# A change to a kernel

A Trainium2 kernel in Tile. Each change is traced through the code before it is run; then its result is given, and at the end why.

## The inputs

From the reference program:

~~~python
kernel_name = 'mk_gnn_ffn_d1_gnn_r16_7a6314'
~~~

The reference program's inputs, by name, type and shape:

~~~text
x: float32 [3125, 256]
src: int32 [103125]
dst: int32 [103125]
L0_gnn_W1: float32 [256, 256]
L0_gnn_b1: float32 [256]
L0_gnn_W2: float32 [256, 256]
L0_gnn_b2: float32 [256]
L0_gnn_prelu_a: float32 []
L0_ffn_gate_w: float32 [256, 8]
L0_ffn_gate_b: float32 [8]
L0_ffn_W1: float32 [8, 256, 512]
L0_ffn_b1: float32 [8, 512]
L0_ffn_W2: float32 [8, 512, 256]
L0_ffn_b2: float32 [8, 256]
~~~

## The kernel

This version passes the check below. Parts that the changes do not touch are left out, as marked.

~~~python
from contextlib import ExitStack
import concourse.bass as bass
import concourse.tile as tile
from concourse import mybir
from concourse.masks import make_identity
from concourse._compat import with_exitstack
F32 = mybir.dt.float32
FR = mybir.dt.float32r
BF = mybir.dt.bfloat16
F16 = mybir.dt.float16
I32 = mybir.dt.int32
AF = mybir.ActivationFunctionType
# ... lines 13 to 20 left out
NT = 25
# ... lines 22 to 54 left out
):
# ... lines 56 to 61 left out
    NT = -(-N // P)
# ... lines 63 to 75 left out
    keep = ctx.enter_context(tc.tile_pool(name="keep", bufs=1))
# ... lines 77 to 89 left out
    acc = keep.tile([P, NT, D + 1], F32, name="acc")
# ... lines 91 to 97 left out
    ps_a = scat.enter_context(tc.tile_pool(name="ps_a", bufs=2, space=bass.MemoryType.PSUM))
# ... lines 99 to 194 left out
    before = []
    for g in range(NG):
# ... lines 197 to 211 left out
        now = []
        for c in range(G):
# ... lines 214 to 220 left out
            for o in now:
# ... lines 222 to 228 left out
            now.append(d)
        before = now
# ... lines 231 to 235 left out
    with tc.tile_pool(name="ablk", bufs=2) as ap_, tc.tile_pool(name="cw_", bufs=2) as cwk, tc.tile_pool(
        name="at", bufs=4
    ) as atp, tc.tile_pool(name="ps_t", bufs=2, space=bass.MemoryType.PSUM) as ps_t, tc.tile_pool(
# ... lines 239 to 241 left out
    ) as ps_p:
        TG = 4
        groups = [list(range(a, min(a + TG, NT))) for a in range(0, NT, TG)]
        def conv(layer):
            wd = D + 1 if layer == 0 else D
            for h in range(NT):
# ... lines 248 to 256 left out
                def turned(g):
# ... lines 258 to 260 left out
                    at = atp.tile([P, TG, P], F32, name="at")
                    nc.scalar.copy(at[:, : len(g), :], pt[:, : len(g), :])
                    return at
                pe = ps_e.tile([P, D + 1], F32, name="pe")
                nxt = turned(groups[0])
                for i, g in enumerate(groups):
                    at = nxt
                    if i + 1 < len(groups):
                        nxt = turned(groups[i + 1])
                    for j, n in enumerate(g):
                        nc.tensor.matmul(
                            pe[:, :wd], at[:, j, :], xw[:, n, :wd], start=(n == 0), stop=(n == NT - 1)
# ... lines 273 to 279 left out
                for n in range(NT):
# ... lines 281 to 284 left out
                    if h == 0:
                        nc.vector.tensor_copy(acc[:, n, :wd], po[:, :wd])
                    else:
                        nc.vector.tensor_tensor(acc[:, n, :wd], po[:, :wd], acc[:, n, :wd], op=ALU.add)
        conv(0)
        nc.vector.tensor_scalar(inv_n, acc[:, :, D], 1.0, None, op0=ALU.max)
# ... lines 291 to 294 left out
        for t in range(NT):
            u = cwk.tile([P, D], F32, name="u")
            nc.vector.scalar_tensor_tensor(
                u, acc[:, t, :D], inv_n[:, t : t + 1], gb[0], op0=ALU.mult, op1=ALU.add
# ... lines 299 to 313 left out
    def prepare(ts):
# ... lines 315 to 317 left out
        for j, t in enumerate(ts):
# ... lines 319 to 321 left out
            nc.vector.scalar_tensor_tensor(
                u, acc[:, t, :D], inv_n[:, t : t + 1], gb[1], op0=ALU.mult, op1=ALU.add
# ... lines 324 to 327 left out
            nc.vector.tensor_tensor(acc[:, t, :D], xt, o, op=ALU.add)
            xf = wk.tile([P, D], F32, name="xf")
            layernorm(xf, acc[:, t, :D], wk)
# ... lines 331 to 359 left out
        for j, t in enumerate(ts):
# ... lines 361 to 366 left out
            nc.vector.tensor_tensor(acc[:, t, :D], pb, acc[:, t, :D], op=ALU.add)
        return xfT, cw
    def experts(ts, xfT, cw):
        n = len(ts)
        w = n * P
        for e in range(E):
# ... lines 373 to 382 left out
            for j, t in enumerate(ts):
                py = ps_y.tile([P, D], F32, name="py")
# ... lines 385 to 389 left out
                nc.vector.scalar_tensor_tensor(
                    acc[:, t, :D], py, cw[:, j, e : e + 1], acc[:, t, :D], op0=ALU.mult, op1=ALU.add
                )
        for t in ts:
            r = rows_of(t)
            nc.sync.dma_start(out[t * P : t * P + r, :], acc[0:r, t, :D])
    blocks = [list(range(a, min(a + TB, NT))) for a in range(0, NT, TB)]
    ready = prepare(blocks[0])
    for i, ts in enumerate(blocks):
        now = ready
        if i + 1 < len(blocks):
            ready = prepare(blocks[i + 1])
        experts(ts, *now)
# ... lines 403 to 407 left out
def _main(ctx, tc, nc, a, out, seen):
    def pool(name, bufs, side="left", **kw):
        return tc.tile_pool(name=name, bufs=bufs, side=side, **kw)
    def apart(now, before, why):
        for o in before:
            tc.declare_no_dep(now.ins, o.ins, reason=why)
        before.append(now)
# ... lines 415 to 517 left out
    def norm_b(c):
        xt = xts.pop(c)
# ... lines 520 to 634 left out
    def advance(k):
        while mms and k:
            if next(mms[0], 0) == 0:
                mms.pop(0)
            else:
                k -= 1
    for b in range(13):
# ... lines 642 to 659 left out
        build(b, k2s.pop(b), step)
# ... lines 661 to 706 left out
    def to_nodes(c, steps):
        c0, w = CH[c]
        acc = [ps_a.tile([P, 512], F32, name=f"acc{k}") for k in range(2)]
        pd = ps_p.tile([P, 512], F32, name="pd", tag="pp")
        for g in range(5):
            ab, ar = ready.pop(g) if c == 0 and g in ready else spread(c0, w, g)
# ... lines 713 to 715 left out
            for q in range(5):
                t = 5 * g + q
                m = P if t < 24 else NR
                for k in range(2):
                    for j in range(2):
                        nc.tensor.matmul(acc[k][:, 0:w], efH[0:m, t, j, k * P : k * P + P], ar[0:m, q, 0:w],
                                         start=(t == 0 and j == 0), stop=(t == NT - 1 and j == 1))
            nc.tensor.matmul(pd[:, 0:w], ones, dp[:, 0:w], start=(g == 0), stop=(g == 4))
            if steps:
                steps.pop(0)()
# ... lines 726 to 730 left out
        for k in range(2):
            gf = wk2.tile([P, 512], F32, name="gf")
            nc.vector.tensor_tensor(gf[:, 0:w], acc[k][:, 0:w], drow[:, 0:w], op=ALU.mult)
# ... lines 734 to 792 left out
    for b in range(13):
        k = 2 if b < 12 else 1
        c0, w = 256 * b, 128 * k
        acc = [ps_a.tile([P, 512], F32, name=f"acc{q}") for q in range(k)]
        for n0 in (0, 10, 20):
# ... lines 798 to 805 left out
            for q in range(k):
                m = P if k == 2 else NR
                for n in range(nn):
                    for j in range(2):
                        v = slice(0, D) if j == 0 else slice(D + 2, W)
                        nc.tensor.matmul(acc[q][0:m, 0:D], ar[:, n, q * P : q * P + m], xw2[:, n0 + n, v],
                                         start=(n0 + n + j == 0), stop=(n0 + n == NT - 1 and j == 1))
        for q in range(k):
            split_ef(2 * b + q, P if k == 2 else NR, acc[q][:, 0:D], None)
# ... lines 815 to 912 left out
    def store(early=False):
        while stores:
            o, i = stores.pop(0)
# ... lines 916 to 930 left out
    def finish1(b, accs):
        k, t, r = span(b)
        u = F[b][1][0:r, 0:k]
        for q in range(k):
            nc.vector.scalar_tensor_tensor(u[:, q], accs[q][0:r, 0:D], dinv[0:r, t + q : t + q + 1], u[:, q],
                                           op0=ALU.mult, op1=ALU.add)
            yield
        xf = gn.tile([P, 2, D], F32, name="xf", bufs=2)
        nc.scalar.activation(xf[0:r, 0:k], u, AF.Relu, scale=-1.0)
        F[b].append(xf)
    def finish2(b):
        k, t, r = span(b)
        xt, lb, xf = F[b]
        u, x2 = lb[0:r, 0:k], xt[0:r, 0:k]
        nc.vector.scalar_tensor_tensor(u, xf[0:r, 0:k], oma[0:r], u, op0=ALU.mult, op1=ALU.add)
        yield
        nc.vector.tensor_tensor(x2, u, x2, op=ALU.add)
        yield
        stores.append((rows_of(out, b), x2))
        st2 = gn.tile([P, 2, 6], F32, name="st2", bufs=2)
        mv2 = gn.tile([P, 2, 2], F32, name="mv2", bufs=2)
        for q in range(k):
            nc.vector.bn_stats(st2[0:r, q], x2[:, q])
            yield
        for q in range(k):
            nc.vector.bn_aggr(mv2[0:r, q], st2[0:r, q])
            yield
        F[b].append(mv2)
# ... lines 959 to 964 left out
    def finish3(b):
        k, t, r = span(b)
        xt, lb, xf, mv2, rs2 = F[b]
        nc.vector.reciprocal(rs2[0:r, 0:k], rs2[0:r, 0:k])
        yield
        for q in range(k):
            nc.vector.tensor_scalar(xf[0:r, q], xt[0:r, q], mv2[0:r, q, 0:1], rs2[0:r, q : q + 1],
                                    op0=ALU.subtract, op1=ALU.mult)
            yield
        stores.append((rows_of(lnd[:, 0:D], b), xf[0:r, 0:k]))
# ... lines 975 to 984 left out
    def finish4(b):
        k, t, r = span(b)
        xfT, pt = F[b]
        nc.vector.tensor_tensor(xfT[:, 1, 0:k, :, 0:r], pt[:, 0:k, :, 0:r], xfT[:, 0, 0:k, :, 0:r], op=ALU.subtract)
        yield
# ... lines 990 to 1000 left out
    def finish5(b):
        k, t, r = span(b)
        pg = F.pop(b)
        nc.vector.tensor_tensor(lgA[0:r, t : t + k], pg[0:r, 0:k], gateb[0:r, None].to_broadcast([r, k, E]), op=ALU.add)
        yield
# ... lines 1006 to 1075 left out
        pos = gw.tile([P, GT, 2], F32, name="pos")[:, 0:k]
        nc.vector.tensor_reduce(pos, mp, AX.X, ALU.add)
        yield 200
        si = gw.tile([P, GT, 2], I32, name="si")[:, 0:k]
        nc.vector.tensor_scalar(si, pos, 1.0 / P, -63.5 / P, op0=ALU.mult, op1=ALU.add)
        yield 100
        sf = sfA[:, i : i + k]
        nc.vector.tensor_copy(sf, si)
        yield 100
        nc.vector.scalar_tensor_tensor(p2A[:, i : i + k], sf[:, :, :, None].to_broadcast([P, k, 2, 2]), float(-P),
                                       pos[:, :, :, None].to_broadcast([P, k, 2, 2]), op0=ALU.mult, op1=ALU.add)
        yield 100
    sq2 = gc.tile([P, NT, 2, 2], F16, name="sq2")
    now = [0]
    def places(n, early):
        s0, s1 = (0, EARLY) if early else (EARLY, SLOTS)
        pc = ps_q.tile([P, E], F32, name="pc", tag="pp")
        nc.tensor.matmul(pc, oneb, base[-1][:, 0], start=True, stop=True)
        yield None
        f = gw.tile([P, 1, E], F32, name="f")
        fi = gw.tile([P, E], I32, name="fi")
        nc.vector.tensor_scalar(fi, pc, 1.0 / P, (-63.5 if early else 63.5) / P, op0=ALU.mult, op1=ALU.add)
        yield 80
        nc.vector.tensor_copy(f[:, 0], fi)
        yield 80
        if not early:
            nc.vector.tensor_tensor(f, f, used, op=ALU.subtract)
            yield 80
        le = gw.tile([P, E, E], F32, name="le")
        nc.vector.tensor_tensor(le, lo, f.to_broadcast([P, E, E]), op=ALU.mult)
        yield 130
        cend = gw.tile([P, 1, E], F32, name="cend")
        nc.vector.tensor_reduce(cend[:, 0, :], le, AX.X, ALU.add)
        yield 130
        S7, ns = E - 1, s1 - s0
        past = gw.tile([1, SLOTS - EARLY, S7], BF, name="past")[:, 0:ns]
        nc.vector.tensor_tensor(past, sl_f[:, 0:ns].to_broadcast([1, ns, S7]),
                                cend[0:1, :, 0:S7].to_broadcast([1, ns, S7]), op=ALU.is_ge)
        yield 7 * ns + 60
        se = gw.tile([1, SLOTS - EARLY], F32, name="se")[:, 0:ns]
        nc.vector.tensor_reduce(se, past, AX.X, ALU.add)
        yield 7 * ns + 60
        nc.vector.tensor_copy(tabs[:, s0:s1], se)
        nc.vector.tensor_tensor(cend, cend, f, op=ALU.subtract)
        yield 150
        if early:
            nc.vector.tensor_scalar(used, cend, -1.0, float(EARLY), op0=ALU.mult, op1=ALU.add)
            yield 80
            nc.vector.tensor_scalar(used, used, 0.0, None, op0=ALU.max)
            yield 80
            nc.vector.tensor_tensor(used, used, f, op=ALU.min)
            yield 80
        else:
            nc.vector.tensor_tensor(cend, cend, used, op=ALU.subtract)
            yield 80
        par = gw.tile([P, 2, E], BF, name="par")
        nc.vector.tensor_copy(par[:, 0], used[:, 0])
        nc.vector.tensor_copy(par[:, 1], cend[:, 0])
        yield 150
        ms = gw.tile([P, 2 * NT, 2], F32, name="ms")[:, 0 : 2 * n]
        for q0 in range(0, 2 * n, 26):
            k = min(26, 2 * n - q0)
            mp = big([k, 2, E], BF)
            mk = mkA[:, 0:n].rearrange("p t j e -> p (t j) e")[:, q0 : q0 + k, None]
            nc.vector.tensor_tensor(mp, mk.to_broadcast([P, k, 2, E]), par[:, None].to_broadcast([P, k, 2, E]),
                                    op=ALU.mult)
            yield 280
            nc.vector.tensor_reduce(ms[:, q0 : q0 + k], mp, AX.X, ALU.add)
            yield 480
        sf = sfA[:, 0:n].rearrange("p t j -> p (t j)")
        nc.vector.tensor_tensor(ms[:, :, 0], sf, ms[:, :, 0], op=ALU.is_ge if early else ALU.is_lt)
        yield 120
        nc.vector.scalar_tensor_tensor(ms[:, :, 0], ms[:, :, 0], 1000.0, sf, op0=ALU.mult, op1=ALU.add)
        yield 120
        nc.vector.tensor_tensor(sq2[:, 0:n].rearrange("p t j o -> p (t j) o"), ms[:, :, 0:1].to_broadcast([P, 2 * n, 2]),
                                ms[:, :, 1:2].to_broadcast([P, 2 * n, 2]), op=ALU.add)
        yield 150
        if early:
            pl = ps_t.tile([P, SLOTS], F32, name="pl", tag="pt4")
        else:
# ... lines 1156 to 1162 stand in the diff
                yield None
            sum_up()
            listing(m0, s0, s1, 2 * n)
            made.append((m0, now[0]))
            yield 750
        yield None
        sum_up()
        yield None
        listed(pl, s0, s1)
        yield 500
    CE = 5
    ohs = {}
    def listing(m0, s0, s1, last):
        m1 = min(m0 + CE, last)
        ns, m = s1 - s0, m1 - m0
        def pairs(ap, n):
            return ap.rearrange("p t j o -> p (t j) o")[:, m0:m1, None, :].to_broadcast([P, m, n // 2, 2])
        def io(n):
            return iof[:, 0:n].rearrange("p (a b) -> p a b", b=2)[:, None].to_broadcast([P, m, n // 2, 2])
        def split(ap):
            return ap.rearrange("p m (a b) -> p m a b", b=2)
        oP = big([CE, P], F16)[:, 0:m]
        nc.vector.tensor_tensor(split(oP), io(P), pairs(p2A, P), op=ALU.is_equal)
        oS = gw.tile([P, CE, SLOTS - EARLY], F16, name="oS", bufs=4)[:, 0:m, 0:ns]
        nc.vector.tensor_tensor(split(oS), io(ns), pairs(sq2, ns), op=ALU.is_equal)
        nc.vector.tensor_tensor(split(oS), split(oS), pairs(v2A, ns), op=ALU.mult)
        ohs[m0] = oP, oS, m, ns, last
    def listing_mm(m0, pl):
        oP, oS, m, ns, last = ohs.pop(m0)
        for q in range(m):
            nc.tensor.matmul(pl[:, 0:ns], oP[:, q], oS[:, q], start=(m0 + q == 0), stop=(m0 + q == last - 1))
    def listed(pl, s0, s1):
        ns = s1 - s0
        gt = gw.tile([P, SLOTS - EARLY], F32, name="lgt")[:, 0:ns]
        nc.vector.tensor_scalar(gt, pl[:, 0:ns], 0.0, None, op0=ALU.is_gt)
        eq = gw.tile([P, SLOTS - EARLY], F32, name="leq")[:, 0:ns]
        nc.vector.tensor_scalar(eq, pl[:, 0:ns], 0.0, None, op0=ALU.is_equal)
        nc.vector.scalar_tensor_tensor(gt, pl[:, 0:ns], float(MID), gt, op0=ALU.add, op1=ALU.subtract)
        nc.vector.tensor_copy(giA[:, s0:s1], gt)
        nc.vector.scalar_tensor_tensor(aiA[:, s0:s1], eq, float(N), gt, op0=ALU.mult, op1=ALU.add)
    def fetch_rows(s):
        xg = xg_pool.tile([P, D + E], F32, name="xg", bufs=XB)
        d = nc.gpsimd.indirect_dma_start(
            out=xg, out_offset=None, in_=lnd, in_offset=bass.IndirectOffsetOnAxis(ap=giA[:, s : s + 1], axis=0)
        )
        if s < EARLY:
            early_reads.append(d)
            for g in late_stores:
                tc.declare_no_dep(d.ins, g.ins, reason="the early tiles are of earlier tokens")
        rows[s] = xg
    rows, xTs, hbs, hTs = {}, {}, {}, {}
    parts = [(b, t0) for b in range(13) for t0 in (0, 9, 18)]
    abs_, ars = {}, {}
    def load(c):
        b, t0 = parts[c]
        tt = min(9, NT - t0)
        w = P * span(b)[0]
        ab = abp.tile([P, 2304], BF, name="ab2")[:, 0 : 9 * w].rearrange("p (n c) -> p n c", n=9)
        nc.sync.dma_start_transpose(ab[:, 0:tt, :], AT[256 * b : 256 * b + w, t0 * P : (t0 + tt) * P])
        abs_[c] = ab
    def convert(c):
        b, t0 = parts[c]
        tt = min(9, NT - t0)
        w = P * span(b)[0]
        ab = abs_.pop(c)
        ar = arp.tile([P, 2304], FR, name="ar2").rearrange("p (n c) -> p n c", n=9)
        h = tt if c >= 26 else (2 * tt + 1) // 3
        nc.scalar.copy(ar[:, 0:h, 0:w], ab[:, 0:h, :])
# ... lines 1231 to 1240 stand in the diff
                for j in range(2):
                    nc.tensor.matmul(acc[q][:, 0:D], ar[0:m, n, q * P : q * P + P], efH[0:m, t, j],
                                     start=(t + j == 0), stop=(t == NT - 1 and j == 1))
    ET = mybir.EngineType
    evs = {}
    def load_regs(s, n):
        _, v = nc.values_load_multi_w_load_instructions(
            tabs[0:1, s : s + n], engines=[ET.PE, ET.DVE], min_val=0, max_val=E - 1,
            skip_runtime_bounds_check_because="a count of at most E - 1 comparisons",
        )
        for q in range(n):
            evs[s + q] = v[q]
    def turn_x1(s):
        xg = rows[s]
        pt = ps_t.tile([P, 4, P], F32, name="pt4", tag="pt4")
        for j in range(2):
            nc.tensor.transpose(pt[:, j], xg[:, j * P : j * P + P], identf)
        xTs[s] = pt
    sched = ExitStack()
    sched.enter_context(tc.manual_schedule(engines={ET.PE, ET.DVE, ET.SP, ET.Activation}))
    for c in range(2):
        load(c)
    convert(0)
    load(2)
    convert(1)
    accs = {}
# ... lines 1267 to 1273 stand in the diff
        for s in range(0, EARLY, 8):
            load_regs(s, min(8, EARLY - s))
        for s in range(XB):
            fetch_rows(s)
        early_done.append(now[0]); print("EARLYDONE", now[0])
        yield "at", TX + 6
        yield from gates(16, 9)
        yield from places(NT, False)
    todo = work()
    wait = [0]
    left = [0]
    def pull(c, one=False):
        now[0] = c
        while c >= wait[0] and left[0] > 0:
            try:
                w = next(todo)
# ... lines 1290 to 1296 stand in the diff
                left[0] -= w + (0 if one else 80)
                if one:
                    break
        return True
    def mix(c, *gens):
        for g in gens:
            for _ in g:
                pull(c, True)
    TX = len(parts)
    for c, (b, t0) in enumerate(parts):
        u, j = divmod(c, 3)
        p1 = u - 1 if u >= 1 else None
        p2 = u - 2 if u >= 2 else None
        if j == 0:
            accs[b] = bank[2 * (u % 2) :][: span(b)[0]]
            before1(b)
        if c + 3 < len(parts):
            load(c + 3)
# ... lines 1315 to 1349 stand in the diff
            turn_x1(1)
    s2.close()
    efp.close()
    fp = ExitStack()
    fc = fp.enter_context(pool("fc", 1, "right", reuse_waits="tile"))
    fh = fp.enter_context(pool("fh", HB, "right", reuse_waits="tile"))
    fw = fp.enter_context(pool("fw", 2, "right", reuse_waits="tile"))
    W2 = fc.tile([P, E, 2, 4, D], FR, name="W2")
    b2c8 = fc.tile([P, E, D], F32, name="b2c8")
    def turn_x2(s):
        pt = xTs[s]
        xT = fw.tile([P, 2, 2, P], FR, name="xT")
        nc.scalar.copy(xT[:, 0], pt[:, 0:2])
        nc.vector.tensor_tensor(xT[:, 1], pt[:, 0:2], xT[:, 0], op=ALU.subtract)
        xTs[s] = xT
        nc.vector.tensor_copy(wcol[:, s : s + 1], rows.pop(s)[:, bass.ds(evs[s] + D, 1)])
        n = s + XB
        if n < (EARLY if s < EARLY else SLOTS):
            fetch_rows(n)
    def turn_x(s):
        turn_x1(s)
        turn_x2(s)
    def hidden(s, hb):
        e = evs[s]
        xT = xTs.pop(s)
        ph = bank[2 + s % 2]
        i = 0
        for k in range(2):
            for wj, xj in ((0, 0), (0, 1), (1, 0)):
                nc.tensor.matmul(ph, xT[:, xj, k], W1[:, bass.ds(e, 1), wj, k].rearrange("p a b -> p (a b)"),
                                 start=(i == 0), stop=(i == 5))
                i += 1
        nc.vector.tensor_tensor(hb, ph, b1c8[:, bass.ds(e, 1)].rearrange("p a b -> p (a b)"), op=ALU.add)
        hbs[s] = hb
    def gelu(s):
        nc.scalar.activation(hbs[s], hbs[s], AF.Gelu)
    def turn_h(s):
        hb = hbs.pop(s)
        pt = ps_t.tile([P, 4, P], F32, name="pt4", tag="pt4")
        for j in range(4):
            nc.tensor.transpose(pt[:, j], hb[:, j * P : j * P + P], identf)
        hT = fl.tile([P, 2, 4, P], FR, name="hT")
        nc.scalar.copy(hT[:, 0], pt)
        nc.vector.tensor_tensor(hT[:, 1], pt, hT[:, 0], op=ALU.subtract)
        hTs[s] = hT
    def result(s):
        hT = hTs.pop(s)
        e = evs.pop(s)
        py = bank[s % 2][:, 0:D]
        i = 0
        for k in range(4):
            for wj, xj in ((0, 0), (0, 1), (1, 0)):
                nc.tensor.matmul(py, hT[:, xj, k], W2[:, bass.ds(e, 1), wj, k].rearrange("p a b -> p (a b)"),
                                 start=(i == 0), stop=(i == 11))
                i += 1
        yo = fl.tile([P, D], F32, name="yo", bufs=3)
        nc.vector.tensor_tensor(yo, py, b2c8[:, bass.ds(e, 1)].rearrange("p a b -> p (a b)"), op=ALU.add)
        nc.scalar.activation(yo, yo, AF.Copy, scale=wcol[:, s : s + 1])
        nc.gpsimd.indirect_dma_start(
            out=out, out_offset=bass.IndirectOffsetOnAxis(ap=aiA[:, s : s + 1], axis=0), in_=yo, in_offset=None,
            compute_op=ALU.add, bounds_check=N - 1, oob_is_err=False,
        )
    turn_x2(0)
    turn_x2(1)
    mix(TX, finish1(12, accs.pop(12)))
    def early(s):
        hidden(s, fh.tile([P, H], F32, name="hb"))
        turn_x(s + 2)
        for e in (0, 1, 2) if s == 0 else (s + 2,):
            if e < E:
                load_w(W2, a["ffn_W2"], slice(e, e + 1), nc.sync)
        store()
        if s == E - 1:
            nc.sync.dma_start(b2c8, bcast(a["ffn_b2"], E * D).rearrange("p (e h) -> p e h", e=E))
    more = {
        0: lambda s: turn(11),
        1: lambda s: (mix(s, finish4(11)), mix(s, finish2(12))),
        2: lambda s: (logits(11), root(12), mix(s, finish5(11)), mix(s, finish3(12))),
        3: lambda s: turn(12),
        4: lambda s: mix(s, finish4(12)),
        5: lambda s: (logits(12), mix(s, finish5(12))),
    }
    for s in range(HB):
        early(s)
        left[0] = 500
        if s in more:
            more[s](TX + s)
        pull(TX + s)
# ... lines 1438 to 1451 left out
    def some(i):
        for _ in range(3):
            if late is None and not pull(TX + HB + i, True):
# ... lines 1455 to 1457 left out
    for i in range(0, SLOTS + 1):
        known = EARLY if late is None or i < late + 2 else SLOTS
        left[0] = BX
# ... lines 1461 to 1486 left out
        if late is not None and i == late + 1:
            while turned < max(EARLY, nxt + 2):
# ... lines 1489 to 1550 left out
~~~

## The check

Each version is built for the chip and then run in the instruction-level simulator with its race detector on. The run must end, and the outputs must be finite and agree with the reference within bounds. A version can fail by a data race, a semaphore race, a deadlock, NaN or inf, wrong values, a read of memory that it has not written, or a refusal by the build. The simulator fills memory that was never written with NaN and refuses most reads of bytes that still belong to an earlier tile. Tile gives a tile its slot at its first write; tiles of one tag take their slots in the order in which the code first writes them, while other ready work may be reordered; a deadlock over slots is found when the kernel is built.

## Change 1, to the kernel above

~~~diff
--- before.py
+++ after.py
@@ -1156,7 +1156,7 @@
             pl = ps_q.tile([P, SLOTS], F32, name="pl", tag="pp")
         made = []
         def sum_up():
-            while made and made[0][1] < now[0]:
+            while made and made[0][1] <= now[0] - 0.5:
                 listing_mm(made.pop(0)[0], pl)
         for m0 in range(0, 2 * n, CE):
             if len(made) == 4:
@@ -1231,10 +1231,12 @@
         if h < tt:
             nc.vector.tensor_copy(ar[:, h:tt, 0:w], ab[:, h:tt, :])
         ars[c] = ar
-    def products(c, acc):
+    def products(c, acc, between):
         b, t0 = parts[c]
         ar = ars.pop(c)
         for q in range(span(b)[0]):
+            if q:
+                between()
             for n in range(min(9, NT - t0)):
                 t = t0 + n
                 m = P if t < 24 else NR
@@ -1267,7 +1269,7 @@
     BUD = (2700, 2700, 2700)
     early_done = []
     def work():
-        for i, k, at in ((0, 8, 17), (8, 4, 23), (12, 4, 29)):
+        for i, k, at in ((0, 8, 17.5), (8, 4, 23.5), (12, 4, 29.5)):
             yield "at", at
             yield from gates(i, k)
         yield from places(16, True)
@@ -1290,7 +1292,7 @@
             except StopIteration:
                 return False
             if w is None:
-                wait[0] = c + 1
+                wait[0] = c + 0.5
             elif type(w) is tuple:
                 wait[0] = max(wait[0], w[1])
             else:
@@ -1315,35 +1317,36 @@
         store(c <= 32)
         if c + 2 < len(parts):
             convert(c + 2)
-        products(c, accs[b])
-        left[0] = BUD[j] if c < 29 else 4000
+        left[0] = 1000
+        products(c, accs[b], lambda: pull(c))
+        left[0] = 2000 if c < 29 else 2500
         if j == 0:
             if p2 is not None:
                 turn(p2)
             if p1 is not None:
-                mix(c, finish1(p1, accs.pop(p1)))
+                mix(c + 0.5, finish1(p1, accs.pop(p1)))
             if u < 8:
                 load_w(W1, a["ffn_W1"], slice(u, u + 1), nc.scalar)
             if u == 8:
                 nc.scalar.dma_start(b1c8, bcast(a["ffn_b1"], E * H).rearrange("p (e h) -> p e h", e=E))
         if j == 1:
             if p2 is not None:
-                mix(c, finish4(p2))
+                mix(c + 0.5, finish4(p2))
                 logits(p2)
             if p1 is not None:
-                mix(c, finish2(p1))
+                mix(c + 0.5, finish2(p1))
         if j == 2:
             before2(b)
             if p1 is not None:
                 root(p1)
             if p2 is not None:
-                mix(c, finish5(p2))
+                mix(c + 0.5, finish5(p2))
             if 1 <= u < 9:
                 split_w(W1, u - 1, nc.gpsimd)
-            pull(c)
+            pull(c + 0.5)
             if p1 is not None:
-                mix(c, finish3(p1))
-        pull(c)
+                mix(c + 0.5, finish3(p1))
+        pull(c + 0.5)
         if c == 37:
             assert early_done, (c, early_done)
             turn_x1(0)
~~~

### Trace

**Step 1. The diff by hunk.**
- `sum_up`: the test `made[0][1] < now[0]` becomes `made[0][1] <= now[0] - 0.5`. It decides when `listing_mm` puts matmuls into `pl` (tag `pt4` early, `pp` late).
- `products`: gains `between`, called before q = 1, so it falls between the matmuls of `acc[0]` and `acc[1]`.
- `work`: the starts 17, 23, 29 become 17.5, 23.5, 29.5.
- `pull`: a `None` sets `wait[0] = c + 0.5`, formerly `c + 1`.
- Main loop: `left[0] = 1000` and `pull(c)` inside `products`, then 2000 or 2500. All later `mix` and `pull` calls take `c + 0.5`. No tile, shape or index changes.

**Step 2. Names and closures.** `lambda: pull(c)` reads the loop variable `c` and is called at once inside `products`, so `c` is the current part. `pull` is defined above the loop. `products` is called with three arguments at its only printed call. `BUD` is merely unused. `todo` is a generator; `pull` is entered from `products`, not from `work`, so it is not re-entered. At c = 0, `left` is 1000 and the first `next(todo)` gives `("at", 17.5)`, so `wait[0]` is 17.5 and the loop stops. `TX` is used in `work` only long after it is set.

**Step 3. Can the gates read logits too soon?** At c = 17, u = 5, j = 2 and p2 = 3, covering t = 6 and 7. The new `pull(17)` sees 17 < 17.5 and does nothing. `mix(17.5, finish5(3))` first runs the `lgA[0:r, t : t + k]` write, then pulls, so `gates(0, 8)` begins with all of t = 0..7 written. At c = 23, p2 = 5 gives t = 10, 11, which `gates(8, 4)` needs. At c = 29, p2 = 7 gives t = 14, 15. Each start keeps its place after the write. For the last gates, `TX + 6` is 45, after `more[5]` runs `finish5(12)` at 44. The half in the starts is what closes this.

**Step 4. An accumulation broken in its middle?** For part c, q = 0 writes `acc[0]`, then pulled matmuls may write `pc`, `pl` or a gates tile, then q = 1 writes `acc[1]`. The groups of `acc` were already left open over three parts, with work between the parts. The Trainium skill's PSUM page says that a `first_mm` clears bits over its own 2 KiB bank only, for the quadrants written. `pc` and `pl` are tiles of `ps_q` and `ps_t`, and live PSUM tiles do not share a bank with the `bank` entries. The bits of `acc[0]` and `acc[1]` survive.

**Step 5. Are all listings summed exactly once?** For n = 16, m0 runs 0, 5, ..., 30: seven chunks, the last with m = 2. Suppose chunks are made at 31 and the list reaches four. `yield None` gives wait 31.5, and on resumption `now[0]` is at least 31.5; 31 <= 31.0 holds, so all four go to `pl`. Halves are exact in floating point. After the last chunk `yield None` again moves time by half a step, so the closing `sum_up` empties `made`. Chunks are popped from the front: `start` is met at m0 + q = 0 first and `stop` at 31 last. `listed` follows another `None`.

**Step 6. Slots of `oS` and `oP`.** At most four chunks are outstanding, and `oS` has `bufs=4`. With four pending, the test on `len(made) == 4` stops before a fifth, and all four are then consumed. The depth of `big` is in left-out lines, but the maximum of four is unchanged; half steps only bring the release forward.

**Step 7. Tag `pp`.** `logits(p2)` at j = 1 presumably fills the tile that `finish5` reads at j = 2 as `pg`. In the main loop `work` holds at most one waiting tile of this tag, `pc` or one in gates. Could the new pull at j = 2 write `pc` while `pg` is held? Yes, but the old pull at the end of j = 1 could equally do so, giving two live tiles. The read of `pc` now comes half a step later instead of a whole one. The buffer count is not printed, so this cannot be closed by number; the printed lines show no increase over two.

**Step 8. Tag `pt4`.** Early `pl` holds one tile until `listed`. At c = 37 `pl` must be finished before `turn_x1(0)`, which the assertion demands. That makes the budget decisive.

**Step 9. Budget to c = 37.** For `places(16, True)` the printed costs besides those with ns are about 80 + 80 + 130 + 130 + 150 + 240 + 150 + 1520 + 390 + 5250 + 500 = 8620. With ns = 24 two steps add 456. Some 25 charges of 80 add 2000: about 11100. `gates(12, 4)` has left-out costs. From 29.5 the budget is 2500, then 3500 per part for c = 30..35, then 2500 for c = 36 and 37, where span is 1 and no `between` runs: 28500 in all, overshoot not counted. About 17000 is left for the gates and their waits. The number of `None` stops also fits: half steps offer about two a part. The assertion should hold.

**Step 10. Gathers against stores.** `fetch_rows` for s < EARLY reads `lnd` rows of t < 16. For columns 0:D the last is made by `finish3(7)` at c = 26 and stored at c = 27 by `store(c <= 32)`. The gathers are emitted after the early places, in or after the parts near 32. Only `late_stores` are exempt from ordering. With c <= 32 flagged early, stores to `lnd` after that carry t >= 16. The rows do not meet.

**Step 11. Order on the engines.** With manual order, a pulled `listing_mm` on PE waits for DVE work emitted earlier, and DVE waits on work emitted earlier, such as PE's matmul into `pc`. `convert(c + 2)` is emitted before `products(c)` as formerly. `load_regs` in a middle pull puts register loads on PE and DVE between matmuls, in the same order relative to their users. No wait points to a later instruction.

**Step 12. After the main loop.** All pulls use integers, `TX + s` or `TX + HB + i`. A wait of c + 0.5 lets the next integer in just as c + 1 did, and `<= now - 0.5` equals `<` on integers. The calls `mix(s, ...)` with small s are still below `wait[0]` and do no work.

**Step 13. Weighing.** No fault follows from the printed lines. The riskiest new access is the pulled PE work between the two accumulators' matmuls; separate PSUM tiles close it, and the half-step starts close the read of `lgA`. Left over are the unseen `pp` and `pt4` depths and the unseen costs of `gates` for the assertion. The forecast is a pass.

Verdict before the run: it passes the check (chance of passing: 86 in 100).

### Result

The version passed the check.

## Why change 1 passed

A near version read memory that it had not written, or went out of bounds:

~~~text
RuntimeError: Attempt to read data for sbuf tensor lgA_7488 (id: 618) accessed memory that's potentially conflicting with
  - gf_5818 (line 732, 
~~~

From that version to this one:

~~~diff
--- before.py
+++ after.py
@@ -1270,5 +1270,5 @@
     early_done = []
     def work():
-        for i, k, at in ((0, 8, 17), (8, 4, 23), (12, 4, 29)):
+        for i, k, at in ((0, 8, 17.5), (8, 4, 23.5), (12, 4, 29.5)):
             yield "at", at
             yield from gates(i, k)
~~~

The easiest place to break is the first read of `lgA`. The call `products(c, accs[b], lambda: pull(c))` adds a pull at c = 17 (u = 5, j = 2) before `mix(c + 0.5, finish5(p2))`. There p2 = 3, and `finish5(3)` writes `lgA` for t = 6 and 7, which `gates(0, 8)` needs.

With the start at 17.5, `pull(17)` fails `c >= wait[0]`. The first pull that can pass comes after the first yield of `finish5(3)`, and that yield follows the write. The same holds at 23.5 (t = 10, 11) and 29.5 (t = 14, 15).

The near version differs only in 17, 23 and 29. Its `pull(17)` opens the gates between the two accumulators, before that write. Its message names `lgA` and the older tile `gf`: the read reached bytes not yet written as `lgA`. The text is cut off, so `gates(0, 8)` at c = 17 is the likely reader.

In the kernel before the change the integer starts were safe, because part 17 had no pull ahead of `mix(c, finish5(p2))`. The deciding rule is the check's refusal of bytes that still belong to an earlier tile, confirmed by the message. The order of writer and reader comes from the code.

On a chip. No chip run of this version is shown, and a pass in the simulator leaves that open.

The trace in hindsight. The forecast was right. Step 3 decided it: "The half in the starts is what closes this", and the near version's run bears that out.

Step 12 gives a false reason: `more[s](TX + s)` hands `TX + s` to the lambdas, so the `s` in `mix(s, ...)` is not small but 40, 41, 43 or 44 (39 + 1, 2, 4, 5). These calls do no work because `wait[0]` is by then `TX + 6` = 45. The conclusion stands.

One count is rounded. Step 9 says "Some 25 charges of 80 add 2000"; the early `places` has 26 numeric yields, at most 2080, so with ns = 24 the total is 11156. Its 8620 and 28500 recount correctly.

Step 4 rests on the unseen definition of `bank`, step 6 on the unseen depth of `big`, steps 7 and 8 on the unseen depths of `pp` and `pt4`, and step 9 on the unseen costs of `gates` and on EARLY. The pass settles for the simulator that these depths suffice and that `assert early_done` held.

To carry over. When a pull of deferred work is added earlier in a loop step, check each start threshold of that work against the new call point. Every tile it reads must already be written in code order there.
